# A change to a kernel

A Trainium2 kernel in raw Bass. Each change is traced through the code before it is run; then its result is given, and at the end why.

## The inputs

From the reference program:

~~~python
kernel_name = 'mk_vit_tower_postln_d1_tok_img1024_r4_55f55a'
~~~

The reference program's inputs, by name, type and shape:

~~~text
x: float32 [64, 3, 96, 96]
L0_tok_W: float32 [256, 768]
L0_tok_b: float32 [256]
L0_tok_cls_token: float32 [1, 1, 256]
L0_tok_pos_embed: float32 [1, 37, 256]
L0_attn_gamma: float32 [256]
L0_attn_W_qkv: float32 [256, 1536]
L0_attn_b_qkv: float32 [1536]
L0_attn_W_a: float32 [256, 1024]
L0_attn_b_a: float32 [1024]
L0_attn_W_out: float32 [512, 256]
L0_attn_b_out: float32 [256]
L0_ffn_phi_w: float32 [2048, 256]
L0_ffn_phi_b: float32 [2048]
L0_ffn_expert_w: float32 [64, 256, 256]
L0_ffn_expert_b: float32 [64, 256]
~~~

## The kernel

This version passes the check below. Parts that the changes do not touch are left out, as marked.

~~~python
import concourse.bass as bass
from concourse import mybir
from contextlib import ExitStack
import math
def vit_tower_kernel(nc, x, tok_w, tok_b, cls_token, pos_embed, gamma, w_qkv, b_qkv, w_a, b_a,
                     w_out, b_out, phi_w, phi_b, expert_w, expert_b, out):
    f32, bf16 = mybir.dt.float32, mybir.dt.bfloat16
    ALU, ACT, AX = mybir.AluOpType, mybir.ActivationFunctionType, mybir.AxisListType
    ds = bass.ds
    NP = 128
    BANK = 512
    IMGS, CIN, IMG, _ = x.shape
    D = tok_w.shape[0]
    T = pos_embed.shape[1]
    PATCH = 16
    SIDE = IMG // PATCH
    KD = D // NP
    TOK = IMGS * T
    KC = CIN * PATCH * PATCH // NP
    XQ = 4
    XB = IMGS // XQ
    XP = XB * SIDE
    PH = SIDE // 2
    INNER = w_out.shape[0]
    NC = INNER // NP
    DH = 64
    GI = 3
    GT = GI * T
    NG = -(-IMGS // GI)
    NPT = 6
    PT = 408
    TP = PT * NPT
    assert TP >= NG * GT and NG % 2 == 0
    NS = phi_w.shape[0]
    NE = expert_w.shape[0]
# ... lines 36 to 38 left out
    HS = NS // 2
# ... lines 40 to 42 left out
    assert TT % 2 == 1 and TP >= TT * NP
    EPS = 1e-5
    TINY = 2.0 ** -64
    NORM_SHIFT = 20
    ctx = ExitStack()
    with ctx:
        def sem(name):
            return ctx.enter_context(nc.semaphore(name))
        WORDS = 53200
        arena = ctx.enter_context(nc.sbuf_tensor("arena", [NP, WORDS], f32))
        PS = ctx.enter_context(nc.psum_tensor("PS", [NP, 8, BANK], f32))
        class Region:
            def __init__(self, start, end):
                self.at, self.end = start, end
            def take(self, *shape):
                n = math.prod(shape)
                a = arena[:, self.at:self.at + n]
                self.at += n
                assert self.at <= self.end, (self.at, self.end)
                if len(shape) == 1:
                    return a
                names = [f"d{i}" for i in range(len(shape))]
                return a.rearrange(f"p ({' '.join(names)}) -> p {' '.join(names)}",
                                   **{names[i]: shape[i] for i in range(1, len(shape))})
        keep = Region(0, WORDS)
        ident = keep.take(NP)
# ... lines 69 to 75 stand in the diff
        wc = [keep.take(KD, 4, NP) for _ in range(2)]
        bc = [keep.take(5) for _ in range(2)]
        AB = 4
        qkst = [keep.take(2, GT) for _ in range(AB)]
        vst = [keep.take(NP) for _ in range(AB)]
        sraw = [keep.take(2, GT) for _ in range(2)]
# ... lines 82 to 89 stand in the diff
        outT = keep.take(NC, TP)
        xnT_at = keep.at
        xnT = keep.take(KD, TP)
        big_at = keep.at
        ra = Region(big_at, WORDS)
        xnat = [ra.take(CIN, PATCH, IMG) for _ in range(2)]
        patchT = [ra.take(KC, SIDE, XP) for _ in range(2)]
        tokW = ra.take(KD, KC * NP)
        tokWT = ra.take(KC, D)
        pos_nat = ra.take(D)
        posT = ra.take(KD, T)
        pos_add = ra.take(D)
        b3f = ra.take(NS + INNER)
        b3h = ra.take((NS + INNER) // 2).bitcast(bf16)
        xord = [Region(xnT_at, big_at).take(KC, SIDE, NP), Region(outT_at, xnT_at).take(KC, SIDE, NP)]
        rn = Region(outT_at, xnT_at)
        nsq = [rn.take(KD, PT) for _ in range(2)]
        nx = [rn.take(PT) for _ in range(2)]
        nl = [rn.take(PT) for _ in range(2)]
        nr = [rn.take(PT) for _ in range(2)]
        nt = [rn.take(PT) for _ in range(2)]
        vev = [rn.take(INNER) for _ in range(2)]
        xst = [rn.take(KD, GT) for _ in range(2)]
        wv = rn.take(KD, INNER)
        raw = h0T
        rb = Region(big_at, WORDS)
# ... lines 116 to 122 stand in the diff
        phi_nat = rc.take(SC, D)
        xs = phi_nat
        wo = rc.take(NC, D)
        bo = rc.take(D)
        h1 = rc.take(TT, D)
        h1T = rc.take(KD, TP)
        ost = [rc.take(NC, NP) for _ in range(2)]
        hst = [rc.take(KD, NP) for _ in range(2)]
        yst = [rc.take(D) for _ in range(2)]
        hn = [rc.take(D) for _ in range(2)]
        chunk_sel = rc.take(NP)
        smx = rc.take(NE)
        ssum = [rc.take(HE) for _ in range(2)]
        est = rc.take(SC, 5)
        ebn = rc.take(SC, 6)
        xtT = [rc.take(KD, NP) for _ in range(2)]
        rd = Region(xnT_at, big_at)
        dl = [rd.take(HS) for _ in range(2)]
        dn = [rd.take(HS) for _ in range(2)]
# ... lines 142 to 144 left out
        we = [rf.take(KD, EC, D) for _ in range(WEB)]
        eb = rf.take(SC, D)
        rg = Region(h0T_at, xnT_at)
        cl = [rg.take(NS) for _ in range(2)]
        cn = [rg.take(NS) for _ in range(2)]
        ct = [rg.take(SC, NP) for _ in range(2)]
        h0_dram = nc.dram_tensor("h0_scratch", (KD, NP, TP), f32, kind="Internal").ap()
        v_dram = nc.dram_tensor("v_scratch", (NG * GT, INNER), f32, kind="Internal").ap()
        qk_dram = nc.dram_tensor("qk_scratch", (NC, 2, NP, TP), f32, kind="Internal").ap()
        waited = sem("waited")
        d_tokw, d_pos, d_gam, d_b3 = sem("d_tokw"), sem("d_pos"), sem("d_gam"), sem("d_b3")
        d_x = [sem(f"d_x{i}") for i in range(2)]
        d_wc = [sem(f"d_wc{i}") for i in range(2)]
        d_wo, d_phi, d_eb = sem("d_wo"), sem("d_phi"), sem("d_eb")
        d_h0, d_wv = sem("d_h0"), sem("d_wv")
        d_v = [sem(f"d_v{i}") for i in range(2)]
        d_qk = [sem(f"d_qk{i}") for i in range(2)]
        d_grp = [sem(f"d_grp{i}") for i in range(AB)]
        v_st, v_mm, v_cp = sem("v_st"), sem("v_mm"), sem("v_cp")
        c_sq, c_ph = sem("c_sq"), sem("c_ph")
        d_ost = [sem(f"d_ost{i}") for i in range(2)]
        d_hst = [sem(f"d_hst{i}") for i in range(2)]
        d_we = [sem(f"d_we{i}") for i in range(WEB)]
        d_st = [sem(f"d_st{i}") for i in range(2)]
        s_const, s_pool, s_act, s_setup, s_pad = sem("s_const"), sem("s_pool"), sem("s_act"), sem("s_setup"), sem("s_pad")
        wt_tr, wt_cp, pos_pre, pos_tr, pos_cp = sem("wt_tr"), sem("wt_cp"), sem("pos_pre"), sem("pos_tr"), sem("pos_cp")
        x_ord = [sem(f"x_ord_{name}") for name in ("act", "dve", "pool")]
        xt_tr, xt_act, xt_dve = sem("xt_tr"), sem("xt_act"), sem("xt_dve")
# ... lines 173 to 180 stand in the diff
        o_mm, o_y, o_bn, o_ve, o_rs, o_h, o_hc, o_tr, o_tc = (
            sem(s) for s in ("o_mm", "o_y", "o_bn", "o_ve", "o_rs", "o_h", "o_hc", "o_tr", "o_tc"))
        m_lg, m_max, m_sub, m_exp, m_sum, m_rc, m_dn, m_x, x_cp = (
            sem(s) for s in ("m_lg", "m_max", "m_sub", "m_exp", "m_sum", "m_rc", "m_dn", "m_x", "x_cp"))
        e_bn, e_ve, e_rs, e_nb, e_th, e_tr, e_tc, e_mm, e_cp = (
            sem(s) for s in ("e_bn", "e_ve", "e_rs", "e_nb", "e_th", "e_tr", "e_tc", "e_mm", "e_cp"))
        f_lg, f_max, f_sub, f_exp, f_sum, f_rc, f_cn, f_tr, f_tc, f_y, f_yb, f_bn, f_ve, f_rs, f_o = (
            sem(s) for s in ("f_lg", "f_max", "f_sub", "f_exp", "f_sum", "f_rc", "f_cn", "f_tr", "f_tc", "f_y", "f_yb",
                             "f_bn", "f_ve", "f_rs", "f_o"))
        CREDITS = [(xt_tr, 24), (xt_act, 2), (xt_dve, 2), (pt_mm, 8), (h0_cp, 4), (n_mm, 2), (n_mx, 2), (pj_cp, 4),
                   (v_mm, 2), (v_cp, 2), (d_v[0], 16), (d_v[1], 16), (a_scp, 1), (a_mk, 2), (a_o, AB), (a_ocp, 2),
                   (o_mm, 2), (o_y, 2), (o_hc, 2), (o_tr, 2), (o_tc, 2),
                   (m_lg, 2), (m_sub, 2), (m_dn, 2), (m_x, 2), (e_tc, 2), (e_mm, 2), (e_cp, 2),
                   (f_lg, 2), (f_sub, 1), (f_cn, 4), (f_tr, 8), (f_tc, 2), (f_y, 2), (f_yb, 2),
                   (d_st[0], 16), (d_st[1], 16)]
        def wait_apart(eng, semaphore, value):
            eng.wait_ge(semaphore, value)
            eng.sem_inc(waited, 1)
        def link(eng, ins, semaphore, value):
            ins.then_inc(semaphore, 1)
            eng.wait_ge(semaphore, value)
# ... lines 202 to 226 left out
                back(t, t % AB, t // AB)
            back(n - 1, (n - 1) % AB, (n - 1) // AB)
        def tiles(eng, n, body):
            with eng.Fori(0, n // 2) as i:
                body(2 * i, 0, i)
                body(2 * i + 1, 1, i)
            if n % 2:
                body(n - 1, 0, n // 2)
        def by_token(a):
            return a[:, :, 0:TOK].rearrange("p r (b t) -> p r t b", t=T)
        def patch_order(eng, copy, q, par, d, who):
            eng.wait_ge(d_x[par], 16 * CIN * (d + 1))
            wait_apart(eng, xt_tr, q * (2 * KC) + 12)
# ... lines 240 to 245 stand in the diff
            sp.dma_start(tokW, tok_w.rearrange("(e p) k -> p e k", p=NP)).then_inc(d_tokw, 16)
            sp.dma_start(pos_nat[0:T], pos_embed[0]).then_inc(d_pos, 16)
            sp.dma_start(pos_add[0:1], cls_token[0]).then_inc(d_pos, 16)
            sp.dma_start(pos_add[1:T], tok_b.rearrange("(a e) -> a e", a=1).to_broadcast([T - 1, D])).then_inc(d_pos, 16)
            xv = x.rearrange("b c (ph i) w -> b ph c (i w)", ph=SIDE)
            def load_x(q, par, d=None):
                for c in range(CIN):
                    sp.dma_start(xnat[par][0:XP, c].rearrange("p i w -> p (i w)"),
                                 xv[q * XB:(q + 1) * XB, :, c, :]).then_inc(d_x[par], 16)
            load_x(0, 0)
            load_x(1, 1)
            sp.dma_start(gam, gamma.rearrange("(k p) -> p k", p=NP), allow_slow_non_contiguous=True).then_inc(d_gam, 16)
            sp.wait_ge(s_const, 1)
# ... lines 259 to 265 left out
                    sp.dma_start(wc[par][:, k, 0:2, :],
                                 w_qkv[k * NP:(k + 1) * NP, :].rearrange("p (s n) -> p s n", s=3)[:, 0:2, c * NP:(c + 1) * NP]
                                 ).then_inc(d_wc[par], 16)
                sp.dma_start(wc[par][:, :, 2:4, :].rearrange("p k s n -> p k (s n)"),
                             w_a.rearrange("(k p) n -> p k n", p=NP)[:, :, c * 2 * NP:(c + 1) * 2 * NP]
                             ).then_inc(d_wc[par], 16)
                sp.dma_start(bc[par][:, 0:3], b_qkv.rearrange("(s c p) -> c p s", s=3, p=NP)[c], allow_slow_non_contiguous=True).then_inc(d_wc[par], 16)
                sp.dma_start(bc[par][:, 3:5], b_a.rearrange("(c p two) -> c p two", two=2, p=NP)[c], allow_slow_non_contiguous=True).then_inc(d_wc[par], 16)
            load_wc(0)
            load_wc(1)
            for q in range(2, XQ):
                for done in x_ord:
                    sp.wait_ge(done, 2 * (q - 1))
# ... lines 279 to 285 stand in the diff
            sp.dma_start(wv, w_qkv.rearrange("(k p) n -> p k n", p=NP)[:, :, 2 * INNER:3 * INNER]).then_inc(d_wv, 16)
            def store_v(n, par, d):
                sp.wait_ge(v_cp, n + 3)
                sp.dma_start(v_dram[ds(n * GT, GT), :], vev[par][0:GT]).then_inc(d_v[par], 16)
            tiles(sp, NG, store_v)
            for c in range(NC):
                if c + 2 < NC:
                    sp.wait_ge(pj_mm, 4 * NPT * (c + 1))
                    sp.wait_ge(pj_cp, 4 + 4 * NPT * (c + 1))
                    load_wc(c + 2)
                if c == 0:
                    sp.wait_ge(d_v[0], 16 + 16 * (NG // 2))
                    sp.wait_ge(d_v[1], 16 + 16 * (NG // 2))
                sp.wait_ge(d_qk[c % 2], 16 * (c // 2 + 1))
                sp.wait_ge(a_o, AB + c * NG)
                def load_group(gi, b, d):
                    sp.wait_ge(a_o, gi + (c * NG + 1))
                    sp.dma_start(qkst[b], qk_dram[c].rearrange("s p n -> p s n")[:, :, ds(gi * GT, GT)]
                                 ).then_inc(d_grp[b], 16)
                    sp.dma_start(vst[b][0:GT], v_dram[ds(gi * GT, GT), c * NP:(c + 1) * NP]).then_inc(d_grp[b], 16)
                by_fours(sp, load_group, 0, NG)
            sp.dma_start(phi_nat, phi_w.rearrange("(c p) d -> p c d", p=NP)).then_inc(d_phi, 16)
            sp.dma_start(wo, w_out.rearrange("(c p) d -> p c d", p=NP)).then_inc(d_wo, 16)
            sp.dma_start(bo, b_out.rearrange("(a n) -> a n", a=1).to_broadcast([NP, D])).then_inc(d_wo, 16)
            sp.wait_ge(a_ocp, 2 + NC * NG)
            def copy_out(t, par, d=None):
                sp.wait_ge(o_mm, t + 1)
                sp.dma_start(ost[par], outT[:, :, ds(t * NP, NP)]).then_inc(d_ost[par], 16)
                sp.dma_start(hst[par], h0_dram.rearrange("k p n -> p k n")[:, :, ds(t * NP, NP)]).then_inc(d_ost[par], 16)
            tiles(sp, TT, copy_out)
# ... lines 316 to 327 left out
            for half in range(2):
                base = half * TT
                sp.wait_ge(m_lg, 2 + base)
                def copy_h1(t, par, d=None):
# ... lines 332 to 334 left out
                    sp.dma_start(hst[par], h1T[:, :, ds(t * NP, NP)]).then_inc(d_hst[par], 16)
                tiles(sp, TT, copy_h1)
# ... lines 337 to 340 left out
            def copy_f(t, par, d=None):
                sp.wait_ge(f_lg, t + 1)
                sp.dma_start(hst[par], h1T[:, :, ds(t * NP, NP)]).then_inc(d_hst[par], 16)
            def store(t, par, rows=NP):
                sp.wait_ge(f_o, t + 1)
                sp.dma_start(out[ds(t * NP, rows), :], hn[par][0:rows]).then_inc(d_st[par], 16)
# ... lines 347 to 359 left out
        @block.gpsimd
        def _(pool):
            g = nc.gpsimd
            for semaphore, n in CREDITS:
                pool.sem_inc(semaphore, n)
            g.memset(b3f, 0.0).then_inc(s_const, 1)
            g.memset(ident, 0.0).then_inc(s_pool, 1)
            g.memset(mask, float(DH) ** -0.5).then_inc(s_pool, 1)
            pool.wait_ge(s_pool, 2)
            g.affine_select(out=ident, in_=ident, compare_op=ALU.not_equal, fill=1.0, base=0,
                            pattern=[[-1, NP]], channel_multiplier=1).then_inc(s_const, 1)
            g.memset(bias3, 0.0).then_inc(s_const, 1)
            g.memset(ones3, 1.0).then_inc(s_const, 1)
# ... lines 373 to 378 stand in the diff
                            pattern=[[1, GT]], channel_multiplier=-1).then_inc(s_pool, 1)
            pool.wait_ge(s_pool, 3)
            m3 = mask.rearrange("p (b t) -> p b t", t=T)
            g.affine_select(out=m3, in_=m3, compare_op=ALU.is_ge, fill=0.0, base=0,
                            pattern=[[-T, GI], [0, T]], channel_multiplier=1).then_inc(s_pool, 1)
            pool.wait_ge(s_pool, 4)
            tiles(pool, XQ, lambda q, par, d: patch_order(pool, g.tensor_copy, q, par, d, 2))
            pool.wait_ge(n_xn, KD * NPT)
            def stage(n, par, d):
                pool.wait_ge(v_mm, n + 1)
                g.tensor_copy(xst[par], xnT[:, :, ds(n * GT, GT)]).then_inc(v_st, 1)
            tiles(pool, NG, stage)
            def apply_masks(c):
                base = c * NG
                def apply_mask(gi, b, d):
                    par = b % 2
                    n = gi + base
                    pool.wait_ge(a_scp, n + 2)
                    pool.wait_ge(a_o, n + 3)
# ... lines 398 to 408 stand in the diff
            pool.wait_ge(s_pool, 5)
            g.memset(h1T[:, :, TOK:TP], 0.0).then_inc(s_pool, 1)
            g.memset(chunk_sel, 1.0).then_inc(s_pool, 1)
            pool.wait_ge(s_pool, 7)
            sel3 = chunk_sel.rearrange("p (e s) -> p e s", s=SL)
            g.affine_select(out=sel3, in_=sel3, compare_op=ALU.is_equal, fill=0.0, base=0,
                            pattern=[[-1, EC], [0, SL]], channel_multiplier=1).then_inc(s_pool, 1)
            pool.wait_ge(s_pool, 8)
            pool.sem_inc(s_pad, 1)
            def out_rstd(t, par, d=None):
                pool.wait_ge(o_ve, t + 1)
                g.tensor_tensor(stat[par][:, 3:4], stat[par][:, 2:3], neghalf, ALU.pow).then_inc(o_rs, 1)
            tiles(pool, TT, out_rstd)
            for half in range(2):
                base = half * TT
                pool.wait_ge(m_x, 2 + base)
                def normalise(t, par, d=None):
# ... lines 426 to 428 left out
                    g.tensor_tensor(dn[par].rearrange("p (n s) -> p n s", s=SL),
                                    dl[par].rearrange("p (n s) -> p n s", s=SL),
                                    ssum[par].unsqueeze(2).to_broadcast([NP, HE, SL]),
                                    ALU.mult).then_inc(m_dn, 1)
                tiles(pool, TT, normalise)
            pool.wait_ge(e_ve, 1)
            g.tensor_tensor(est[:, :, 3], est[:, :, 2], neghalf.to_broadcast([NP, SC]), ALU.pow).then_inc(e_rs, 1)
            pool.wait_ge(e_mm, 2 + SC)
            def combine_norm(t, par, d=None):
                pool.wait_ge(f_rc, t + 1)
                pool.wait_ge(f_tr, 4 * t + 4)
                for h in range(2):
                    part = slice(h * HS, (h + 1) * HS)
                    g.tensor_tensor(cn[par][:, part].rearrange("p (n s) -> p n s", s=SL),
                                    cl[par][:, part].rearrange("p (n s) -> p n s", s=SL),
                                    ssum[par].unsqueeze(1).to_broadcast([NP, HE, SL]),
                                    ALU.mult).then_inc(f_cn, 1)
            def combine_rstd(t, par, d=None):
                pool.wait_ge(f_ve, t + 1)
                g.tensor_tensor(stat[par][:, 3:4], stat[par][:, 2:3], neghalf, ALU.pow).then_inc(f_rs, 1)
# ... lines 449 to 456 left out
        def _(act):
            a = nc.scalar
            for j in range(3):
                act.wait_ge(wt_tr, j + 1)
                a.activation(tokWT[:, 2 * j:2 * j + 2, :].rearrange("p k e -> p (k e)"), PS[:, j, :], ACT.Copy
                             ).then_inc(wt_cp, 1)
            def patch_copies(q, par, d=None):
                act.wait_ge(pt_mm, 4 * q + 4)
                for u in range(0, 2 * KC, 2):
                    act.wait_ge(xt_tr, q * (2 * KC) + u + 25)
                    a.activation(patchT[par][:, u // 2, 0:PH, :].rearrange("p w r -> p (w r)"),
                                 PS[:, u % 4, 0:PH * XP], ACT.Copy).then_inc(xt_act, 1)
            def copy_act(dst, src):
                return a.activation(dst, src, ACT.Copy)
# ... lines 471 to 477 stand in the diff
            def norm_rsqrt(n, par, d=None):
                act.wait_ge(n_mx, n + 3)
                a.activation(nl[par], nx[par], ACT.Ln, scale=2.0 ** NORM_SHIFT).then_inc(n_ln, 1)
                act.wait_ge(n_ln, n + 1)
                a.activation(nr[par], nl[par], ACT.Exp, scale=-0.5, bias=0.5 * NORM_SHIFT * math.log(2.0)
                             ).then_inc(n_rs, 1)
            staggered(act, NPT, norm_square, norm_rsqrt)
            def project_copies(c):
                par = c % 2
                act.wait_ge(d_wc[par], 80 * (c // 2 + 1))
                if c == 0:
# ... lines 489 to 495 stand in the diff
                    cols = ds(n * PT, PT)
                    u0 = (n + c * NPT) * 4
                    for tag, (dst, b) in enumerate(((raw[:, 0, cols], 3), (raw[:, 1, cols], 4),
                                                    (qk[par][:, 0, cols], 0), (qk[par][:, 1, cols], 1))):
# ... lines 500 to 526 stand in the diff
                a.activation(vev[par][0:GT], PS[0:GT, 4 + par, :], ACT.Copy).then_inc(v_cp, 1)
            def attend_copies(c):
                base = c * NG
                def front(gi, b, d):
                    n = gi + base
                    act.wait_ge(a_s, n + 1)
                    act.wait_ge(a_mk, n + 1)
                    a.activation(sraw[b % 2][0:GT], PS[0:GT, 4:6, 0:GT], ACT.Copy).then_inc(a_scp, 1)
                def back(gi, b, d):
                    n = gi + base
                    act.wait_ge(a_o, n + AB + 1)
                    a.activation(outT[:, c, ds(gi * GT, GT)], PS[:, 6 + b % 2, 0:GT], ACT.Copy).then_inc(a_ocp, 1)
                staggered4(act, NG, front, back)
            project_copies(0)
            for c in range(NC):
                phasor_scale(c)
                if c == 0:
# ... lines 544 to 550 stand in the diff
            for j in range(2 * KD * 2):
                act.wait_ge(ph_tr, j + 1)
                k, s = j // 4, j % 4
                a.activation(phiT[:, k, s * BANK:(s + 1) * BANK], PS[:, s, :], ACT.Copy).then_inc(ph_cp, 1)
            def keep_h1(t, par, rows=NP):
                act.wait_ge(o_h, t + 1)
                a.activation(h1[0:rows, ds(t, 1), :], hn[par][0:rows].unsqueeze(1), ACT.Copy).then_inc(o_hc, 1)
                act.wait_ge(o_tr, t + 3)
                a.activation(h1T[:, :, ds(t * NP, rows)],
                             PS[:, 6 + par, 0:D].rearrange("p (k n) -> p k n", k=KD)[:, :, 0:rows], ACT.Copy
                             ).then_inc(o_tc, 1)
            act.wait_ge(s_pad, 1)
            with act.Fori(0, TT // 2) as i:
                keep_h1(2 * i, 0)
                keep_h1(2 * i + 1, 1)
            keep_h1(TT - 1, 0, LASTR)
            for half in range(2):
                def dispatch_exp(t, par, d=None):
                    act.wait_ge(m_sub, t + half * TT + 3)
                    a.activation(dl[par], dl[par], ACT.Exp).then_inc(m_exp, 1)
                tiles(act, TT, dispatch_exp)
            act.wait_ge(e_nb, 1)
            for j in range(SC):
                a.activation(xs[:, j], xs[:, j], ACT.Tanh, bias=est[:, j, 4:5], scale=est[:, j, 3:4]).then_inc(e_th, 1)
# ... lines 575 to 578 left out
            def combine_exp(t, par, d=None):
                act.wait_ge(f_sub, t + 2)
                a.activation(cl[par], cl[par], ACT.Exp).then_inc(f_exp, 1)
# ... lines 582 to 596 left out
        def _(dve):
            v = nc.vector
            dve.wait_ge(d_pos, 48)
            v.tensor_tensor(pos_nat[0:T], pos_nat[0:T], pos_add[0:T], ALU.add).then_inc(pos_pre, 1)
            dve.wait_ge(d_gam, 16)
            link(dve, v.tensor_scalar(gam, gam, math.sqrt(D), None, ALU.mult), s_setup, 1)
            dve.wait_ge(pos_tr, 1)
            v.tensor_copy(posT.rearrange("p k t -> p (k t)"), PS[:, 3, 0:KD * T]).then_inc(pos_cp, 1)
            dve.wait_ge(pos_cp, 1)
            def patch_copies(q, par, d=None):
# ... lines 607 to 611 left out
                for j in range(4):
                    e, half = j // 2, j % 2
                    dve.wait_ge(pt_mm, 8 + 4 * q + j + 1)
                    src = PS[:, 4 + j, 0:PH * XP].rearrange("p (w b s) -> p s b w", w=PH, b=XB)
                    dst = h0T[:, e, ds(q * (XB * T), XB * T)].rearrange("p (b t) -> p b t", t=T)[:, :, 1:T] \
                        .rearrange("p b (s w) -> p s b w", s=SIDE)
                    add = posT[:, e, 1:T].rearrange("p (s w) -> p s w", s=SIDE)
                    for s in range(SIDE):
                        ins = v.tensor_tensor(dst[:, s, :, half * PH:(half + 1) * PH], src[:, s],
                                              add[:, s, half * PH:(half + 1) * PH].unsqueeze(1).to_broadcast([NP, XB, PH]),
                                              ALU.add)
                    ins.then_inc(h0_cp, 1)
            staggered(dve, XQ, lambda q, par, d: patch_order(dve, v.tensor_copy, q, par, d, 1), patch_copies)
            v.tensor_copy(h0T[:, :, 0:TOK].rearrange("p k (b t) -> p k b t", t=T)[:, :, :, 0],
# ... lines 626 to 632 stand in the diff
                link(dve, v.tensor_copy(bias3[row, 0:nb], b3h[row, 0:nb]), s_setup, 3 + 3 * r)
                link(dve, v.tensor_tensor(b3f[0:65], b3f[0:65], b3h[0:65, 0:nb], ALU.subtract), s_setup, 4 + 3 * r)
            dve.wait_ge(h0_cls, 1)
            def norm_max(n, par, d=None):
                dve.wait_ge(n_mm, n + 3)
                v.tensor_scalar(nx[par], PS[:, par, 0:PT], 1e-24, None, ALU.max).then_inc(n_mx, 1)
            def norm_apply(n, par, d=None):
                dve.wait_ge(n_rs, n + 1)
                link(dve, v.tensor_tensor(nt[par], nr[par], nr[par], ALU.mult), n_nw, 3 * n + 1)
                link(dve, v.scalar_tensor_tensor(nt[par], nt[par], -0.5, nx[par], ALU.mult, ALU.mult), n_nw, 3 * n + 2)
                link(dve, v.scalar_tensor_tensor(nr[par], nt[par], 1.5, nr[par], ALU.add, ALU.mult), n_nw, 3 * n + 3)
                for k in range(KD):
                    v.scalar_tensor_tensor(xnT[:, k, ds(n * PT, PT)], h0T[:, k, ds(n * PT, PT)], gam[:, k:k + 1],
                                           nr[par], ALU.mult, ALU.mult).then_inc(n_xn, 1)
            staggered(dve, NPT, norm_max, norm_apply)
            dve.wait_ge(n_xn, KD * NPT)
# ... lines 649 to 691 stand in the diff
                link(dve, v.tensor_tensor(yst[par], PS[:, 4 + par, 0:D], bo, ALU.add), o_y, t + 3)
                v.bn_stats(bn6[par], yst[par]).then_inc(o_bn, 1)
                wait_apart(dve, o_bn, 2 * t + 1)
                link(dve, v.bn_aggr(stat[par][:, 0:2], bn6[par]), o_bn, 2 * t + 2)
                v.tensor_scalar(stat[par][:, 2:3], stat[par][:, 1:2], EPS, None, ALU.add).then_inc(o_ve, 1)
            def out_norm(t, par, d=None):
                dve.wait_ge(o_rs, t + 1)
                dve.wait_ge(o_hc, t + 1)
                dve.wait_ge(o_tr, t + 1)
                v.tensor_scalar(hn[par], yst[par], stat[par][:, 0:1], stat[par][:, 3:4], ALU.subtract, ALU.mult
                                ).then_inc(o_h, 1)
            staggered(dve, TT, out_stats, out_norm)
            for half in range(2):
                base = half * TT
                dve.wait_ge(m_dn, 2 + base)
                def dispatch(t, par, d=None):
# ... lines 708 to 711 left out
                    link(dve, v.tensor_reduce(smx[:, 0:HE], lg, AX.X, ALU.max), m_max, n + 1)
                    dve.wait_ge(m_dn, n + 1)
                    v.tensor_tensor(ex, lg, smx[:, 0:HE].unsqueeze(2).to_broadcast([NP, HE, SL]), ALU.subtract
                                    ).then_inc(m_sub, 1)
                    dve.wait_ge(m_exp, n + 1)
                    link(dve, v.tensor_reduce(ssum[par], ex, AX.X, ALU.add), m_sum, n + 1)
                    v.reciprocal(ssum[par], ssum[par]).then_inc(m_rc, 1)
                tiles(dve, TT, dispatch)
# ... lines 720 to 730 left out
            v.tensor_scalar(est[:, :, 2], est[:, :, 1], EPS, None, ALU.add).then_inc(e_ve, 1)
            dve.wait_ge(e_rs, 1)
            v.scalar_tensor_tensor(est[:, :, 4], est[:, :, 0], -1.0, est[:, :, 3], ALU.mult, ALU.mult).then_inc(e_nb, 1)
# ... lines 734 to 736 left out
            def combine_front(t, par, d=None):
                lg = PS[:, 0:4, :].rearrange("p b f -> p (b f)").rearrange("p (n s) -> p n s", s=SL)
                dve.wait_ge(f_lg, t + 3)
                link(dve, v.tensor_reduce(smx[:, 0:SL], lg.rearrange("p n s -> p s n"), AX.X, ALU.max), f_max, t + 1)
                dve.wait_ge(f_cn, 2 * t + 2)
                v.tensor_tensor(cl[par].rearrange("p (n s) -> p n s", s=SL), lg,
                                smx[:, 0:SL].unsqueeze(1).to_broadcast([NP, NE, SL]), ALU.subtract).then_inc(f_sub, 1)
            def combine_sum(t, par, d=None):
                dve.wait_ge(f_exp, t + 1)
                link(dve, v.tensor_reduce(ssum[par], cl[par].rearrange("p (n s) -> p s n", s=SL), AX.X, ALU.add),
                     f_sum, t + 1)
                v.reciprocal(ssum[par], ssum[par]).then_inc(f_rc, 1)
            def combine_stats(t, par, d=None):
                dve.wait_ge(f_y, t + 3)
                link(dve, v.tensor_tensor(yst[par].unsqueeze(1), PS[:, 6 + par:7 + par, 0:D], h1[:, ds(t, 1), :], ALU.add),
# ... lines 752 to 754 left out
                link(dve, v.bn_aggr(stat[par][:, 0:2], bn6[par]), f_bn, 2 * t + 2)
                v.tensor_scalar(stat[par][:, 2:3], stat[par][:, 1:2], EPS, None, ALU.add).then_inc(f_ve, 1)
            def combine_out(t, par, d):
                dve.wait_ge(f_rs, t + 1)
                dve.wait_ge(d_st[par], 16 * d + 16)
                v.tensor_scalar(hn[par], yst[par], stat[par][:, 0:1], stat[par][:, 3:4], ALU.subtract, ALU.mult
                                ).then_inc(f_o, 1)
            combine_front(0, 0)
            combine_sum(0, 0)
            with dve.Fori(0, TT // 2) as i:
                combine_front(2 * i + 1, 1)
                combine_stats(2 * i, 0)
                combine_sum(2 * i + 1, 1)
                combine_out(2 * i, 0, i)
                combine_front(2 * i + 2, 0)
                combine_stats(2 * i + 1, 1)
                combine_sum(2 * i + 2, 0)
                combine_out(2 * i + 1, 1, i)
            combine_stats(TT - 1, 0)
            combine_out(TT - 1, 0, TT // 2)
        @block.tensor
# ... lines 776 to 782 stand in the diff
                                       tokW[:, e, kc * NP:(kc + 1) * NP], ident)
                if kc % 2:
                    ins.then_inc(wt_tr, 1)
            pe.wait_ge(pos_pre, 1)
            for k in range(KD):
                ins = t_.transpose(PS[:, 3, k * T:(k + 1) * T], pos_nat[0:T, k * NP:(k + 1) * NP], ident[0:T, 0:T])
            ins.then_inc(pos_tr, 1)
            pe.wait_ge(wt_cp, 3)
            pe.wait_ge(pos_cp, 1)
            def patches(q, par, d):
                for done in x_ord:
                    pe.wait_ge(done, 2 * q + 2)
                for u in range(2 * KC):
# ... lines 796 to 811 left out
            tiles(pe, XQ, patches)
# ... lines 813 to 818 left out
            tiles(pe, NPT, norm_sum)
            pe.wait_ge(n_xn, KD * NPT)
            pe.wait_ge(s_setup, 10)
            def project(c):
                par = c % 2
                pe.wait_ge(d_wc[par], 80 * (c // 2 + 1))
                with pe.Fori(0, NPT) as n:
                    u0 = (n + c * NPT) * 4
                    for tag in range(4):
                        pe.wait_ge(pj_cp, u0 + tag + 1)
                        for k in range(KD):
# ... lines 830 to 833 left out
                            ins = t_.matmul(PS[:, tag, 0:PT], w, xnT[:, k, ds(n * PT, PT)], start=k == 0, stop=k == KD - 1)
                        ins.then_inc(pj_mm, 1)
            def values(n, par, d):
# ... lines 837 to 843 left out
            def attend(c):
                base = c * NG
                uses = [len(range(b, NG, AB)) for b in range(AB)]
                def front(gi, b, d):
# ... lines 848 to 850 left out
                    for h in range(2):
                        rows = slice(h * DH, (h + 1) * DH)
# ... lines 853 to 862 left out
                staggered4(pe, NG, front, back)
            project(0)
            pe.wait_ge(d_wv, 16)
            tiles(pe, NG, values)
            project(1)
            pe.wait_ge(v_cp, 2 + NG)
# ... lines 869 to 883 left out
            def out_product(t, par, d):
                pe.wait_ge(d_ost[par], 32 * d + 32)
                pe.wait_ge(o_y, t + 1)
                pe.wait_ge(a_ocp, 2 + NC * NG)
# ... lines 888 to 907 left out
            def logits(bank, col, n_banks, par):
                for s in range(n_banks):
                    cols = slice(col + s * BANK, col + (s + 1) * BANK)
                    t_.matmul(PS[:, bank + s, :], ones3[0:65], bias3[0:65, cols], start=True, stop=False)
                    for k in range(KD):
                        ins = t_.matmul(PS[:, bank + s, :], hst[par][:, k], phiT[:, k, cols], start=False, stop=k == KD - 1)
# ... lines 914 to 917 left out
            for half in range(2):
# ... lines 919 to 929 left out
                def accumulate(t, par, last=False):
                    pe.wait_ge(m_dn, t + base + 3)
                    for j in range(SC // 2):
                        ins = t_.matmul(PS[:, 4 + j // 2, (j % 2) * D:(j % 2 + 1) * D], dn[par][:, j * NP:(j + 1) * NP],
                                        h1[:, t, :] if last else h1[:, ds(t, 1), :], start=False, stop=False,
# ... lines 935 to 954 left out
            for j in range(SC):
# ... lines 956 to 961 left out
                for e in range(EC):
                    rows = slice(e * SL, (e + 1) * SL)
# ... lines 964 to 973 left out
            def combine(t, par, d=None):
# ... lines 975 to 981 left out
                def add(b):
# ... lines 983 to 991 left out
                add(0)
                turn(2)
                add(1)
                turn(3)
                add(2)
                add(3).then_inc(f_y, 1)
# ... lines 998 to 1007 left out
def kernel(**inputs):
# ... lines 1009 to 1014 left out
    for name in _INS:
        a = _np.ascontiguousarray(inputs[name])
        arrays[f"in_{name}_dram"] = a
        args.append(nc.dram_tensor(f"in_{name}_dram", a.shape, _mybir.dt.from_np(a.dtype), kind="ExternalInput").ap())
    n_img, n_tok, n_ch = inputs['x'].shape[0], inputs['L0_tok_pos_embed'].shape[1], inputs['L0_tok_W'].shape[0]
# ... lines 1020 to 1023 left out
~~~

## The check

Each version is built for the chip and then run in the instruction-level simulator with its race detector on. The run must end, and the outputs must be finite and agree with the reference within bounds. A version can fail by a data race, a semaphore race, a deadlock, NaN or inf, wrong values, a read of memory that it has not written, or a refusal by the build. The simulator fills memory that was never written with NaN and refuses most reads of bytes that still belong to an earlier tile.

## Change 1, to the kernel above

~~~diff
--- before.py
+++ after.py
@@ -69,7 +69,8 @@
         ones = keep.take(NP)
         mask = keep.take(GT)
         gam = keep.take(KD)
-        neghalf = keep.take(1)
+        powers = keep.take(3)
+        neghalf, half_, minus1 = powers[:, 0:1], powers[:, 1:2], powers[:, 2:3]
         bias3 = keep.take((NS + INNER) // 2).bitcast(bf16)
         ones3 = keep.take(NP // 2).bitcast(bf16)
         zeros3 = keep.take(NP // 2).bitcast(bf16)
@@ -82,8 +83,8 @@
         smk = [keep.take(2, GT) for _ in range(2)]
         stat = [keep.take(4) for _ in range(2)]
         bn6 = [keep.take(6) for _ in range(2)]
-        scan1 = keep.take(2, IMGS)
-        scan2 = keep.take(2, IMGS)
+        scan1 = [keep.take(2, IMGS // 2) for _ in range(2)]
+        scan2 = [keep.take(2, IMGS // 2) for _ in range(2)]
         h0T_at = keep.at
         h0T = keep.take(KD, TP)
         outT_at = keep.at
@@ -116,7 +117,6 @@
         pha = rb.take(3, TP)
         cum = rb.take(2, TP)
         mag = rb.take(2, TP)
-        inv = cum[:, 1]
         qk = [rb.take(2, TP) for _ in range(2)]
         rc = Region(big_at, WORDS)
         phiT = rc.take(KD, NS)
@@ -173,8 +173,8 @@
         pt_mm, h0_cp, h0_cls = sem("pt_mm"), sem("h0_cp"), sem("h0_cls")
         n_sq, n_mm, n_mx, n_ln, n_rs, n_nw, n_xn = (sem(s) for s in ("n_sq", "n_mm", "n_mx", "n_ln", "n_rs", "n_nw", "n_xn"))
         pj_mm, pj_cp = sem("pj_mm"), sem("pj_cp")
-        c_chain, c_m2, c_ln, c_t, c_s, c_mx, c_inv, c_qk, c_nw = (
-            sem(s) for s in ("c_chain", "c_m2", "c_ln", "c_t", "c_s", "c_mx", "c_inv", "c_qk", "c_nw"))
+        c_chain, c_m2, c_raw, c_abs, c_exp, c_t, c_s, c_mx, c_inv, c_qk = (
+            sem(s) for s in ("c_chain", "c_m2", "c_raw", "c_abs", "c_exp", "c_t", "c_s", "c_mx", "c_inv", "c_qk"))
         sc_step = sem("sc_step")
         a_s, a_scp, a_mk, a_o, a_ocp = (sem(s) for s in ("a_s", "a_scp", "a_mk", "a_o", "a_ocp"))
         ph_tr, ph_cp = sem("ph_tr"), sem("ph_cp")
@@ -240,6 +240,7 @@
             for kc in (2 * who, 2 * who + 1):
                 src = xnat[par][0:XP, kc // 2, 8 * (kc % 2):8 * (kc % 2) + 8].rearrange("p i (w j) -> p w i j", j=PATCH)
                 copy(xord[par][0:XP, kc].rearrange("p w (i j) -> p w i j", j=PATCH), src).then_inc(x_ord[who], 1)
+        HALVES = [slice(0, IMGS // 2 * T), slice(IMGS // 2 * T, TP)]
         block = ctx.enter_context(nc.Block())
         @block.sync
         def _(sp):
@@ -279,7 +280,7 @@
                 load_x(q, q % 2)
             sp.wait_ge(h0_cp, 4 + 4 * XQ)
             sp.wait_ge(h0_cls, 1)
-            sp.wait_ge(s_const, 9)
+            sp.wait_ge(s_const, 11)
             for k in range(KD):
                 sp.dma_start(h0_dram[k], h0T[:, k]).then_inc(d_h0, 16)
             sp.wait_ge(h0_cp, 4 + 4 * XQ)
@@ -373,6 +374,8 @@
             g.memset(zeros3, 0.0).then_inc(s_const, 1)
             g.memset(ones, 1.0).then_inc(s_const, 1)
             g.memset(neghalf, -0.5).then_inc(s_const, 1)
+            g.memset(half_, 0.5).then_inc(s_const, 1)
+            g.memset(minus1, -1.0).then_inc(s_const, 1)
             for k in range(KD):
                 g.memset(h0T[:, k, TOK:TP], 0.0).then_inc(s_const, 1)
             g.affine_select(out=mask, in_=mask, compare_op=ALU.is_ge, fill=0.0, base=0,
@@ -398,11 +401,23 @@
                     g.tensor_tensor(smk[par][0:GT], sraw[par][0:GT], mask[0:GT].unsqueeze(1).to_broadcast([GT, 2, GT]),
                                     ALU.mult).then_inc(a_mk, 1)
                 by_fours(pool, apply_mask, 0, NG)
+            def power(dst, src, exponent):
+                return g.tensor_tensor(dst, src, exponent.to_broadcast([NP, dst.shape[1]]), ALU.pow)
             for c in range(NC):
+                for h, cols in enumerate(HALVES):
+                    pool.wait_ge(c_m2, 2 * c + h + 1)
+                    pool.wait_ge(c_raw, 2 * c + h + 1)
+                    power(mag[:, 1, cols], mag[:, 0, cols], half_).then_inc(c_abs, 1)
+                for h, cols in enumerate(HALVES):
+                    pool.wait_ge(c_t, 2 * c + h + 1)
+                    power(mag[:, 0, cols], mag[:, 0, cols], minus1).then_inc(c_s, 1)
+                if c:
+                    apply_masks(c - 1)
+                for h, cols in enumerate(HALVES):
+                    pool.wait_ge(c_mx, 2 * c + h + 1)
+                    power(mag[:, 1, cols], mag[:, 0, cols], minus1).then_inc(c_inv, 1)
                 pool.wait_ge(c_qk, 2 * (c + 1))
                 pool.dma_start(qk_dram[c].rearrange("s p n -> p s n"), qk[c % 2]).then_inc(d_qk[c % 2], 16)
-                if c:
-                    apply_masks(c - 1)
             apply_masks(NC - 1)
             pool.wait_ge(a_ocp, 2 + NC * NG)
             g.memset(h1[LASTR:NP, TT - 1], 0.0).then_inc(s_pool, 1)
@@ -471,7 +486,7 @@
             staggered(act, XQ, lambda q, par, d: patch_order(act, copy_act, q, par, d, 0), patch_copies)
             act.wait_ge(h0_cp, 4 + 4 * XQ)
             act.wait_ge(h0_cls, 1)
-            act.wait_ge(s_const, 9)
+            act.wait_ge(s_const, 11)
             def norm_square(n, par, d=None):
                 act.wait_ge(n_mm, n + 1)
                 a.activation(nsq[par], h0T[:, :, ds(n * PT, PT)], ACT.Square).then_inc(n_sq, 1)
@@ -489,7 +504,7 @@
                     act.wait_ge(n_xn, KD * NPT)
                     act.wait_ge(d_h0, 16 * KD)
                 else:
-                    act.wait_ge(c_ph, 3 * c)
+                    act.wait_ge(c_ph, 4 * c)
                 if c >= 2:
                     act.wait_ge(d_qk[par], 16 * (c // 2))
                 with act.Fori(0, NPT) as n:
@@ -500,27 +515,15 @@
                         act.wait_ge(pj_mm, u0 + tag + 1)
                         a.activation(dst, PS[:, tag, 0:PT], ACT.Identity, bias=bc[par][:, b:b + 1]).then_inc(pj_cp, 1)
             def phasor_scale(c):
-                s0 = 4 * c
                 act.wait_ge(pj_cp, 4 + 4 * NPT * (c + 1))
                 if c:
                     act.wait_ge(c_qk, 2 * c)
-                for part in range(2):
-                    a.activation(mag[:, part], raw[:, part], ACT.Square).then_inc(c_sq, 1)
-                act.wait_ge(c_m2, c + 1)
-                a.activation(mag[:, 0], mag[:, 0], ACT.Ln).then_inc(s_act, 1)
-                act.wait_ge(s_act, s0 + 1)
-                a.activation(mag[:, 1], mag[:, 0], ACT.Exp, scale=0.5).then_inc(s_act, 1)
-                act.wait_ge(s_act, s0 + 2)
-                a.activation(mag[:, 1], mag[:, 1], ACT.Exp, scale=-1.0).then_inc(s_act, 1)
-                act.wait_ge(s_act, s0 + 3)
-                a.activation(mag[:, 1], mag[:, 1], ACT.Ln, bias=1.0).then_inc(c_ln, 1)
-                act.wait_ge(c_t, c + 1)
-                a.activation(mag[:, 0], mag[:, 0], ACT.Exp, scale=-1.0).then_inc(c_s, 1)
-            def inverse(c):
-                act.wait_ge(c_mx, c + 1)
-                a.activation(mag[:, 1], mag[:, 0], ACT.Ln).then_inc(s_act, 1)
-                act.wait_ge(s_act, 4 * c + 4)
-                a.activation(mag[:, 1], mag[:, 1], ACT.Exp, scale=-1.0).then_inc(c_inv, 1)
+                for cols in HALVES:
+                    for part in range(2):
+                        a.activation(mag[:, part, cols], raw[:, part, cols], ACT.Square).then_inc(c_sq, 1)
+                for h, cols in enumerate(HALVES):
+                    act.wait_ge(c_abs, 2 * c + h + 1)
+                    a.activation(mag[:, 0, cols], mag[:, 1, cols], ACT.Exp, scale=-1.0).then_inc(c_exp, 1)
             def values(n, par, d):
                 act.wait_ge(v_mm, n + 3)
                 act.wait_ge(d_v[par], 16 * d + 16)
@@ -544,7 +547,6 @@
                     tiles(act, NG, values)
                 if c + 1 < NC:
                     project_copies(c + 1)
-                inverse(c)
                 if c:
                     attend_copies(c - 1)
             attend_copies(NC - 1)
@@ -626,7 +628,7 @@
                           posT[:, :, 0:1].to_broadcast([NP, KD, IMGS])).then_inc(h0_cls, 1)
             nb = NS + INNER
             dve.wait_ge(d_b3, 96)
-            dve.wait_ge(s_const, 9)
+            dve.wait_ge(s_const, 11)
             for r in range(3):
                 row = slice(32 * r, 32 * r + 1)
                 link(dve, v.tensor_copy(b3h[0:65, 0:nb], b3f[0:65]), s_setup, 2 + 3 * r)
@@ -649,43 +651,57 @@
             v.memset(cum[:, :, TOK:TP], 0.0).then_inc(s_setup, 1)
             dve.wait_ge(s_setup, 11)
             pt_, ct_ = by_token(pha), by_token(cum)
-            CH = 4
+            STEP = 6
             for c in range(NC):
                 par = c % 2
-                l0 = CH * c
                 dve.wait_ge(pj_cp, 4 + 4 * NPT * (c + 1))
-                dve.wait_ge(c_sq, 2 * (c + 1))
-                link(dve, v.tensor_tensor(mag[:, 0], mag[:, 0], mag[:, 1], ALU.add), c_chain, l0 + 1)
-                link(dve, v.tensor_scalar(mag[:, 1], mag[:, 0], TINY, math.sqrt(TINY), ALU.is_lt, ALU.mult), c_chain, l0 + 2)
-                link(dve, v.tensor_tensor(raw[:, 0], raw[:, 0], mag[:, 1], ALU.add), c_chain, l0 + 3)
-                v.tensor_scalar(mag[:, 0], mag[:, 0], TINY, None, ALU.max).then_inc(c_m2, 1)
-                dve.wait_ge(c_ln, c + 1)
-                v.scalar_tensor_tensor(mag[:, 0], mag[:, 0], 0.5, mag[:, 1], ALU.mult, ALU.add).then_inc(c_t, 1)
-                dve.wait_ge(c_s, c + 1)
-                v.scalar_tensor_tensor(pha[:, 2], raw[:, 1], -1.0, mag[:, 0], ALU.mult, ALU.mult).then_inc(c_ph, 1)
-                v.tensor_tensor(pha[:, 0], raw[:, 0], mag[:, 0], ALU.mult).then_inc(c_ph, 1)
-                v.tensor_tensor(pha[:, 1], raw[:, 1], mag[:, 0], ALU.mult).then_inc(c_ph, 1)
-                dve.wait_ge(c_ph, 3 * (c + 1))
-                s0 = c * (1 + 3 * (T - 1))
+                for h, cols in enumerate(HALVES):
+                    l0 = 3 * (2 * c + h)
+                    dve.wait_ge(c_sq, 4 * c + 2 * h + 2)
+                    link(dve, v.tensor_tensor(mag[:, 0, cols], mag[:, 0, cols], mag[:, 1, cols], ALU.add), c_chain, l0 + 1)
+                    link(dve, v.tensor_scalar(mag[:, 1, cols], mag[:, 0, cols], TINY, math.sqrt(TINY), ALU.is_lt, ALU.mult),
+                         c_chain, l0 + 2)
+                    v.tensor_scalar(mag[:, 0, cols], mag[:, 0, cols], TINY, None, ALU.max).then_inc(c_m2, 1)
+                    link(dve, v.tensor_tensor(raw[:, 0, cols], raw[:, 0, cols], mag[:, 1, cols], ALU.add), c_chain, l0 + 3)
+                    dve.sem_inc(c_raw, 1)
+                for h, cols in enumerate(HALVES):
+                    dve.wait_ge(c_exp, 2 * c + h + 1)
+                    v.scalar_tensor_tensor(mag[:, 0, cols], mag[:, 0, cols], 1.0, mag[:, 1, cols], ALU.add, ALU.mult
+                                           ).then_inc(c_t, 1)
+                for h, cols in enumerate(HALVES):
+                    dve.wait_ge(c_s, 2 * c + h + 1)
+                    v.scalar_tensor_tensor(pha[:, 2, cols], raw[:, 1, cols], -1.0, mag[:, 0, cols], ALU.mult, ALU.mult
+                                           ).then_inc(c_ph, 1)
+                    v.tensor_tensor(pha[:, 0:2, cols], raw[:, :, cols],
+                                    mag[:, 0:1, cols].to_broadcast([NP, 2, cols.stop - cols.start]), ALU.mult).then_inc(c_ph, 1)
+                dve.wait_ge(c_ph, 4 * (c + 1))
+                s0 = c * (1 + STEP * (T - 1))
                 link(dve, v.tensor_copy(ct_[:, :, 0, :], pt_[:, 0:2, 0, :]), sc_step, s0 + 1)
                 UN = 4
+                HI = IMGS // 2
                 with dve.Fori(0, (T - 1) // UN) as i:
                     for u in range(UN):
                         t = i * UN + (u + 1)
-                        before = ct_[:, :, ds(i * UN + u, 1), :]
-                        n = s0 + 1 + 3 * (i * UN + u)
-                        v.tensor_tensor(scan1.unsqueeze(2), before,
-                                        pt_[:, 0:1, ds(t, 1), :].to_broadcast([NP, 2, 1, IMGS]), ALU.mult).then_inc(sc_step, 1)
-                        link(dve, v.tensor_tensor(scan2.unsqueeze(2), before, pt_[:, 1:3, ds(t, 1), :], ALU.mult),
-                             sc_step, n + 2)
-                        link(dve, v.tensor_tensor(ct_[:, :, ds(t, 1), :], scan1.unsqueeze(2), scan2[:, ::-1].unsqueeze(2), ALU.add),
-                             sc_step, n + 3)
-                v.tensor_scalar(mag[:, 0], cum[:, 0], 1e-10, None, ALU.max).then_inc(c_mx, 1)
-                dve.wait_ge(c_inv, c + 1)
-                link(dve, v.tensor_tensor(inv, mag[:, 0], mag[:, 1], ALU.mult), c_chain, l0 + 4)
-                link(dve, v.scalar_tensor_tensor(inv, inv, 2.0, mag[:, 1], ALU.subtract, ALU.mult), c_nw, c + 1)
-                v.scalar_tensor_tensor(qk[par][:, 1], inv, -1.0, qk[par][:, 1], ALU.mult, ALU.mult).then_inc(c_qk, 1)
+                        n = s0 + 1 + STEP * (i * UN + u)
+                        for h in range(2):
+                            im = slice(h * HI, (h + 1) * HI)
+                            before = ct_[:, :, ds(i * UN + u, 1), im]
+                            dve.wait_ge(sc_step, n - 1 + h)
+                            v.tensor_tensor(scan1[h].unsqueeze(2), before,
+                                            pt_[:, 0:1, ds(t, 1), im].to_broadcast([NP, 2, 1, HI]), ALU.mult).then_inc(sc_step, 1)
+                            v.tensor_tensor(scan2[h].unsqueeze(2), before, pt_[:, 1:3, ds(t, 1), im], ALU.mult
+                                            ).then_inc(sc_step, 1)
+                        for h in range(2):
+                            im = slice(h * HI, (h + 1) * HI)
+                            dve.wait_ge(sc_step, n + 2 * h + 2)
+                            v.tensor_tensor(ct_[:, :, ds(t, 1), im], scan1[h].unsqueeze(2), scan2[h][:, ::-1].unsqueeze(2),
+                                            ALU.add).then_inc(sc_step, 1)
+                dve.wait_ge(sc_step, s0 + 1 + STEP * (T - 1))
+                for cols in HALVES:
+                    v.tensor_scalar(mag[:, 0, cols], cum[:, 0, cols], 1e-10, None, ALU.max).then_inc(c_mx, 1)
                 v.tensor_tensor(qk[par][:, 0], qk[par][:, 0], cum[:, 0], ALU.mult).then_inc(c_qk, 1)
+                dve.wait_ge(c_inv, 2 * (c + 1))
+                v.tensor_tensor(qk[par][:, 1], mag[:, 1], qk[par][:, 1], ALU.mult).then_inc(c_qk, 1)
             dve.wait_ge(d_wo, 32)
             def out_stats(t, par, d=None):
                 dve.wait_ge(o_mm, t + 3)
@@ -776,7 +792,7 @@
         def _(pe):
             t_ = nc.tensor
             pe.wait_ge(d_tokw, 16)
-            pe.wait_ge(s_const, 9)
+            pe.wait_ge(s_const, 11)
             for kc in range(KC):
                 for e in range(KD):
                     ins = t_.transpose(PS[:, kc // 2, (kc % 2) * D + e * NP:(kc % 2) * D + (e + 1) * NP],
~~~

### Trace

1. Hunks in order.
 - `powers` replaces `neghalf`: three words, with slices `neghalf`, `half_`, `minus1`.
 - `scan1`/`scan2` become two half-width buffers each.
 - The `inv` alias on `cum[:, 1]` goes.
 - Semaphores: `c_ln`, `c_nw` go; `c_raw`, `c_abs`, `c_exp` come.
 - `HALVES` is added: two column slices.
 - `s_const` target 9 becomes 11 on sync, ACT, DVE and PE; two memsets are added on Pool.
 - Pool gets `power`, three power stages per c, and `apply_masks(c - 1)` between the second and third.
 - ACT: `c_ph` target 3c becomes 4c; `phasor_scale` is rewritten around `c_abs`; `inverse` is removed.
 - DVE: magnitude, phasor, scan and reciprocal are rewritten by halves; a scan step counts 6.

2. Sizes. The prologue fits SIDE=6, T=37, IMGS=64: GT=111, NG=22, NG*GT=2442 ≤ TP=2448, TOK=2368. D=256 gives KD=2, and INNER=512 gives NC=4. `HALVES` is [0,1184) and [1184,2448). The scan buffers keep their total, 4 × 64 words against 2 × 128. Growth is 2 words. `rb` takes 7344+4896+4896+9792 = 26928 words. `keep` ends near 25986, leaving 27214. It fits.

3. `s_const`. Pool increments are b3f, ident, bias3, ones3, zeros3, ones, neghalf = 7, plus half_ and minus1 = 9, plus KD=2 = 11. The target agrees. Is `half_` written before Pool's first power? Pool waits `n_xn`, DVE produces that after `dve.wait_ge(s_const, 11)`, and so the memset has landed.

4. DVE magnitude, c=0. h=0 waits `c_sq` 2 and h=1 waits 4; ACT emits two squares per half in that order. `c_chain` runs 1,2,3 then 4,5,6, matching l0 = 0 and 3. `c_m2` marks the max. `dve.sem_inc(c_raw, 1)` stands behind the link's wait on l0+3, so the raw add has finished reading `mag[:, 1, cols]` before Pool overwrites it. These accesses are ordered.

5. Values. Pool makes |z|, ACT makes e^-|z|, DVE makes (1+e^-|z|)|z|, Pool inverts it. The old code formed exp(-(0.5 ln m2 + ln(1+e^-|z|))), the same quantity. The reciprocal of max(cum, 1e-10) replaces a Newton step with the same sign. `c_ph` rises twice per half, 4 per c, matching `4 * c` on ACT.

6. Scan, c=0, first step: n=1. h=0 waits 0 and h=1 waits 1; the link has already waited for 1. Products bring 2,3,4,5. Add h0 waits n+2=3 and add h1 waits n+4=5; the adds bring 6 and 7. Next n=7: h0 waits 6 (add h0) and h1 waits 7 (add h1). Middle step 18 has n=109: waits 108, 109, 111, 113, and its adds end at 115. Last step has n=211 and ends at 217 = `s0 + 1 + 6*36`, which is the next s0. The intermediate targets rest on one engine's increments arriving in order; the Trainium skill's VectorE and TensorE pages call the VectorE queue strict FIFO. Each `scan1[h]` is rewritten only after its own add. The scan holds.

7. Does the removed `inverse` take a needed wait away? ACT's next squares wait `c_qk` 2c, which follows `c_inv`. `phiT` over `pha` is written after `attend_copies(NC - 1)`, whose groups need `d_qk`, issued behind `pool.wait_ge(c_qk, 2 * (c + 1))`. That covers the old `c_mx` order.

8. Moved `apply_masks`, c=1. It needs ACT `attend_copies(0)`, which sits after `phasor_scale(1)` and `project_copies(2)`. Those need `c_abs` 4 and `c_ph` 8, whose Pool parts come before the masks. The DMA of c=0 is already issued. Pool's third power stage of c=1 comes later, and ACT asks for `c_qk` 4 only in `phasor_scale(2)`, after `attend_copies(0)`. No cycle is formed by this move.

9. Start of the Pool loop, c=0. ACT now waits on Pool inside `phasor_scale(0)`: `act.wait_ge(c_abs, 2 * c + h + 1)`. What does Pool do before its first power? In program order it runs `tiles(pool, NG, stage)`, all 22 trips, each with `pool.wait_ge(v_mm, n + 1)`. `v_mm` carries a credit of 2, so stages 0 and 1 go free; stage n ≥ 2 needs the matmul of `values(n-2)` on PE.

10. What lets PE advance through `values`? Its result goes to banks 4 and 5, read by ACT as `PS[0:GT, 4 + par, :]`, followed by `.then_inc(v_cp, 1)`. The wait inside PE's `values` is in left-out lines. The printed credit `(v_cp, 2)`, the two banks and the offsets `v_cp, n + 3` on SP and `2 + NG` on PE show the scheme: the third value product must follow ACT's first copy, since it overwrites that copy's bank. Any other signal of that read, such as `d_v`, which starts from `v_cp`, also needs ACT to have issued that copy.

11. Where does ACT run `values`? The order is `project_copies(0)`, then `phasor_scale(0)`, then under `if c == 0:` the line `tiles(act, NG, values)`. So no value copy exists until `phasor_scale(0)` ends.

12. Run by hand. PE finishes `project(0)`. ACT finishes its copies and four squares, then stops at `c_abs` ≥ 1. DVE raises `c_m2` and `c_raw` and stops at `c_exp` ≥ 1. Pool does stages 0 and 1 at once; PE does values 0 and 1, bringing `v_mm` to 4; Pool does stages 2 and 3. PE's values(2) needs ACT's copy 0, and Pool's stage 4 needs `v_mm` ≥ 5, which is values(2). ACT waits on Pool, Pool on PE, PE on ACT.

13. Could anything break the ring? `c_abs` is incremented only in Pool's new loop and is not in `CREDITS`. Nothing on a queue passes a blocked wait: the sequencer stays at its wait. The old `phasor_scale(0)` waited only on DVE (`c_m2`, `c_t`), and DVE waited only on ACT there, so Pool being busy with stages cost nothing. The new dependency makes the ring on every schedule, since 22 stages far exceed the four that can run.

14. Weighing. Operands, counts and scan order hold, and no memory race appears before the stop. The certain fault is the ring at c=0: ACT at `c_abs`, Pool in `stage(4)` at `v_mm`, PE in `values(2)` awaiting the first value copy. One link lies on an unprinted wait, but the two banks force it. The forecast is a hang.

Verdict before the run: it deadlocks (chance of passing: 3 in 100).

### Result

The version deadlocked.

~~~text
DeadlockException: Deadlock detected!
simulate(): machine quiescent with 24 timeline(s) still parked — deadlock:
  core 0 I-1397: parked on SemWait { wait: SyncWait { sync_type: semaphore, id: 169, ant_name: Some("c_abs"), wait_mode: sem_ge_imm, wait_value: Some(1), wait_reg: None }, receive_overhead_ns: 8 }
  core 0 I-2607: parked on SemWait { wait: SyncWait { sync_type: semaphore, id: 170, ant_name: Some("c_exp"), wait_mode: sem_ge_imm, wait_value: Some(1), wait_reg: None }, receive_overhead_ns: 7 }
  core 0 I-4431: parked on SemWait { wait: SyncWait { sync_type: semaphore, id: 124, ant_name: Some("v_cp"), wait_mode: sem_ge_reg, wait_value: None, wait_reg: Some("PE_tmp_4427") }, receive_overhead_ns: 29 }
[cut]
~~~

## Trying a fix

Step 12 found it: the message parks I-1397 on `c_abs` 1, I-2607 on `c_exp` 1 and I-4431, with a `PE_tmp_4427` register, on `v_cp`; the rest is cut. ACT must issue its value copies before `phasor_scale(0)`, which keeps the new Pool powers.

~~~diff
--- before.py
+++ after.py
@@ -542,8 +542,7 @@
                 staggered4(act, NG, front, back)
             project_copies(0)
+            tiles(act, NG, values)
             for c in range(NC):
                 phasor_scale(c)
-                if c == 0:
-                    tiles(act, NG, values)
                 if c + 1 < NC:
                     project_copies(c + 1)
~~~

The value copies need PE products, Pool stages and SP stores, none of which printed waits tie to the phasor work, so Pool can finish its 22 stages and reach the powers. No count or space changes, and `vev` does not overlap `mag` or `raw`. Later mask stages follow the powers ACT needs. The risk is a left-out wait, or a race or numerical fault in the rewritten halves that the stop hid. Chance of passing: 87 in 100.

The patched version passed the check.

The run confirms that the ring is gone and that nothing behind it fails the check; the patched version was not run on a chip. The patch cures the fault. It puts the squares of c=0 behind the value copies, where the original kernel issues them in front.

"ACT must issue its value copies before `phasor_scale(0)`" is too strong: running Pool's first c=0 powers before its `stage` loop likely breaks the ring too, untested.

## Why change 1 failed

The deciding rule, from the code, is that each engine meets its waits in program order, so work queued behind a wait cannot help to satisfy it. Before the change `phasor_scale(0)` had no wait on Pool, so ACT reached `values` whatever Pool still had to do.

A chip would hang too: the Trainium skill's hang page lists unsatisfiable semaphore waits as a cause. Not run there.

The trace in hindsight. The forecast was right, and by the right cause; steps 9 to 12 decided it.

Step 13 is false where it says the old scale "waited only on DVE (`c_m2`, `c_t`), and DVE waited only on ACT there". The old code there also waits on `pj_cp`, in lines the change keeps, and on ACT's own `s_act`, and DVE's `link` calls wait on its own `c_chain`. No wait on Pool is among them, so the conclusion stands.

Step 6 misplaces its source in "VectorE and TensorE pages call the VectorE queue strict FIFO": those words stand on the TensorE and PSUM pages. The DVE state page says "one in-order queue".

Step 10 inferred a wait in left-out PE lines; the `v_cp` entry confirms it. Step 2's shapes were also inferred from printed sizes. The scan and the other rewritten halves, which steps 4 to 6 could judge only by reading, ran to the end in the patched version and passed.

To carry over. When work moves to another engine, check what that engine must finish before it reaches the work, and whether that backlog depends on code the newly waiting engine runs only after its wait.
